# A change to a kernel

A Trainium2 kernel in raw Bass. Each change is traced through the code before it is run; then its result is given, and at the end why.

## The inputs

From the reference program:

~~~python
kernel_name = 'mk_decoder_postln_d2_seqx_r8_d99d10'
~~~

The reference program's inputs, by name, type and shape:

~~~text
x: float32 [64, 128, 128]
ctx_1024: float32 [64, 77, 128]
fside_BxSxS2_0: float32 [64, 128, 77]
mask_BxSxS2_ik1: int32 [64, 128, 77]
L0_attn_fw_Win: float32 [128, 512]
L0_attn_fw_convw: float32 [256, 4]
L0_attn_fw_convb: float32 [256]
L0_attn_fw_Wx: float32 [256, 40]
L0_attn_fw_Wdt: float32 [8, 256]
L0_attn_fw_bdt: float32 [256]
L0_attn_fw_Alog: float32 [256, 16]
L0_attn_fw_D: float32 [256]
L0_attn_fw_Wout: float32 [256, 128]
L0_attn_bw_Win: float32 [128, 512]
L0_attn_bw_convw: float32 [256, 4]
L0_attn_bw_convb: float32 [256]
L0_attn_bw_Wx: float32 [256, 40]
L0_attn_bw_Wdt: float32 [8, 256]
L0_attn_bw_bdt: float32 [256]
L0_attn_bw_Alog: float32 [256, 16]
L0_attn_bw_D: float32 [256]
L0_attn_bw_Wout: float32 [256, 128]
L0_attn_fwn_w: float32 [128]
L0_attn_fwn_b: float32 [128]
L0_attn_fin_w: float32 [128]
L0_attn_fin_b: float32 [128]
L0_attn_ff_W1: float32 [128, 256]
L0_attn_ff_b1: float32 [256]
L0_attn_ff_W2: float32 [256, 128]
L0_attn_ff_b2: float32 [128]
L0_xattn_wq_k: float32 [128, 128]
L0_xattn_wq_b: float32 [128]
L0_xattn_wk_k: float32 [128, 128]
L0_xattn_wk_b: float32 [128]
L0_xattn_wv_k: float32 [128, 128]
L0_xattn_wv_b: float32 [128]
L0_xattn_wo_k: float32 [128, 128]
L0_xattn_wo_b: float32 [128]
L0_ffn_ln1_g: float32 [128]
L0_ffn_ln1_b: float32 [128]
L0_ffn_ln2_g: float32 [128]
L0_ffn_ln2_b: float32 [128]
L0_ffn_wq: float32 [128, 128]
L0_ffn_bq: float32 [128]
L0_ffn_wk: float32 [128, 128]
L0_ffn_bk: float32 [128]
L0_ffn_wv: float32 [128, 128]
L0_ffn_bv: float32 [128]
L0_ffn_wo: float32 [128, 128]
L0_ffn_bo: float32 [128]
L0_ffn_gate_w: float32 [128, 8]
L0_ffn_gate_b: float32 [8]
L0_ffn_w1: float32 [8, 128, 512]
L0_ffn_b1: float32 [8, 512]
L0_ffn_w2: float32 [8, 512, 128]
L0_ffn_b2: float32 [8, 128]
L1_attn_Wq: float32 [128, 128]
L1_attn_Wk: float32 [128, 128]
L1_attn_Wv: float32 [128, 128]
L1_attn_Wo: float32 [128, 128]
L1_attn_qn_w: float32 [8]
L1_attn_kn_w: float32 [8]
L1_xattn_wq_w: float32 [128, 128]
L1_xattn_wq_b: float32 [128]
L1_xattn_wk_w: float32 [128, 128]
L1_xattn_wk_b: float32 [128]
L1_xattn_wv_w: float32 [128, 128]
L1_xattn_wv_b: float32 [128]
L1_xattn_wo_w: float32 [128, 128]
L1_xattn_wo_b: float32 [128]
L1_ffn_clip_x: float32 [1]
L1_ffn_clip_down: float32 [1]
L1_ffn_w_gate: float32 [352, 128]
L1_ffn_w_up: float32 [352, 128]
L1_ffn_w_down: float32 [128, 352]
~~~

## The kernel

This version passes the check below. Parts that the changes do not touch are left out, as marked.

~~~python
from contextlib import ExitStack
import numpy as np
import concourse.bass as bass
from concourse import mybir
F32 = mybir.dt.float32
BF16 = mybir.dt.bfloat16
I32 = mybir.dt.int32
ALU = mybir.AluOpType
ACT = mybir.ActivationFunctionType
AX = mybir.AxisListType
P = 128
B, S, D = 64, 128, 128
S2 = 77
H, DH = 16, 8
GB = 4
NG = B // GB
GT = GB * S
EPS = 1e-5
MASK = (125.0, 61.0 * 2 ** 17, 9.0 * 2 ** 9)
class Count:
    def __init__(self, sem, per):
        self.sem, self.per = sem, per
    def at(self, t, j=0):
        v = t * self.per + j
        return max(v, 0) if isinstance(v, int) else v
class Chain:
    def __init__(self, sem):
        self.sem, self.base, self.n = sem, 0, 0
# ... lines 29 to 49 left out
def attention(nc, const, banks, tag, x_in, x_out, wq, wk, wv, wo, scale, bq=None, bk=None, bv=None, bo=None,
              ctx=None, mask=None, gate=None, ln=None, rms=None, normed=True):
    sk = S if ctx is None else S2
    kt = GB * sk
# ... lines 54 to 56 left out
    VW = H // 2 * VC
# ... lines 58 to 60 left out
    half_pow = const["half_pow"]
    norm_at = (-8, -7)
    if rms:
        slot = {"x": -8, "qt": -7, "kt": -6, "qn": -3, "kn": -2, "v": 3}
        later = {"v": 1, "high": 0, "middle": 1, "squares": 0, "root": 1, "norm": 2}
    elif ln is not None:
# ... lines 67 to 72 left out
    nu = {u: n for n, u in enumerate(uses)}
    Q, K = ("qn", "kn") if rms else ("q", "k")
# ... lines 75 to 79 left out
    with ExitStack() as st:
        def sb(name, shape, dt=F32):
            return st.enter_context(nc.sbuf_tensor(f"{tag}_{name}", shape, dt))
        def sem(name, per=1):
            return Count(nc.alloc_semaphore(f"{tag}_{name}"), per)
# ... lines 85 to 87 left out
        bqk = sb("bqk", [P, 2])
        bvb = sb("bvb", [P, D])
        bob = sb("bob", [P, D])
        lnw = sb("lnw", [P, 2, D])
# ... lines 92 to 97 left out
        gp = sb("gp", [P, 2, GB, S2]) if gate is not None else None
        xn = sb("xn", [P, GB, D]) if ln is not None else None
# ... lines 100 to 104 left out
        qtok = sb("qtok", [P, 2, GB, D]) if rms else None
        sq = sb("sq", [P, 2, GB * D]) if rms else None
        ms = sb("ms", [P, 3, 2, GB * H]) if rms else None
        eps = sb("eps", [P, 1]) if rms else None
        Qs = sb("Qs", [P, 2, H, GT], BF16)
        Ks = sb("Ks", [P, 2, H, kt], BF16)
        vS = sb("vS", [P, 2, GB, D])
        vB = sb("vB", [P, 2, H, VT])
        sm = sb("sm", [P, 2, H, S2]) if mask is not None else None
        den = sb("den", [P, 8, H]) if gate is not None else None
        nm = sb("nm", [P, 2, 3, H])
        nmp = sb("nmp", [P, 2, PARTS, H], BF16)
        nmT = sb("nmT", [P, 2, S], BF16)
        pT = sb("pT", [P, 2, H, S])
        ou = sb("ou", [P, 2, S])
        rden = sb("rden", [P, H])
        on = sb("on", [P, D])
        oT = sb("oT", [P, S])
        r = sb("r", [P, 2, D])
        stat = sb("stat", [P, 2, 8])
# ... lines 125 to 131 stand in the diff
        s_ps = sem("parts_stored", 16 * (PARTS + 1)); s_stk = [sem(f"stack_loaded{l}", 16 * (PARTS + 1)) for l in range(2)]
        s_ln = sem("front_var", 1); s_lp = sem("front_pow", 1); s_xn = sem("front_norm", 1)
        s_neg = sem("neg_ready"); s_sq = sem("squares", 2); s_ms = sem("sums_of_squares", 2); s_rt = sem("roots"); s_qn = sem("qk_normed", 2)
        s_S = sem("scores", 4); s_Sf = sem("scores_used", 4); s_nmp = sem("max_parts"); s_T = sem("max_transposed")
# ... lines 136 to 141 left out
        s_xb = sem("residual_biased"); s_store = sem("stored"); s_bq = sem("q_bias_scaled"); s_dve = nc.alloc_semaphore(f"{tag}_dve_done")
        s_pool = nc.alloc_semaphore(f"{tag}_pool_chain")
        s_step = nc.alloc_semaphore(f"{tag}_passed")
        s_use = s_st if gate is None else s_S
        s_read = s_Sf if gate is None else s_e
# ... lines 147 to 152 stand in the diff
        o_g = x_out.rearrange("(g b) t d -> g t b d", b=GB)
        def columns(t, half, u, lo, n):
            c = 2 * half + u
            return t[:, 4 * c:4 * c + 4, u * VC + lo:u * VC + lo + n]
        def heads(t):
# ... lines 158 to 181 stand in the diff
                sp.dma_start(xp[:, par], x_g[g]).then_inc(s_xp.sem, 16)
                if ctx is not None:
                    sp.dma_start(cx[0:S2], ctx.rearrange("(g b) t d -> g t b d", b=GB)[g]).then_inc(s_xp.sem, 16)
                if mask is not None:
                    sp.dma_start(mi[:], mask.rearrange("(g b) t d -> g t b d", b=GB)[g]).then_inc(s_xp.sem, 16)
            def load_gate(g, par):
                if gate is not None:
                    sp.wait_ge(s_pg.sem, s_pg.at((g - 1) * GB))
                    sp.sem_inc(s_step, 1)
                    sp.dma_start(gp[:, par], gate.rearrange("(g b) t d -> g t b d", b=GB)[g]).then_inc(s_gp[par].sem, 16)
            def save_parts(g, par):
# ... lines 193 to 196 left out
                sp.wait_ge(s_lo.sem, s_lo.at(g, 2))
                at = 0
                for part, times in enumerate(K_TIMES):
# ... lines 200 to 205 stand in the diff
                sp.wait_ge(s_ps.sem, s_ps.at(g + 1))
                sp.wait_ge(s_use.sem, s_use.at((g - 1) * GB))
                at = 0
                for parts in K_TIMES:
                    fill(Qs[at * DH:(at + parts) * DH, par], dram_q[par, 0:parts])
                    at += parts
                fill(Ks[0:ROWS, par], dram_k[par])
            def residual(g, par):
                sp.wait_ge(s_store.sem, s_store.at((g - 1) * 16))
                sp.sem_inc(s_step, 1)
                sp.dma_start(xr[:, par], x_g[g]).then_inc(s_xr[par].sem, 16)
# ... lines 217 to 220 left out
            def turn(i, first=False, last=False):
                for l in range(2):
# ... lines 223 to 228 left out
                        store(g - 2, l)
                    if not (last and l):
                        load_gate(g + 1, 1 - l)
# ... lines 232 to 237 stand in the diff
            sp.wait_ge(s_zero.sem, NZ)
            fill_stack(0, 0)
            turn(0, first=True)
            with sp.Fori(1, TURNS - 1) as i:
                turn(i)
            turn(TURNS - 1, last=True)
            for l in range(2):
                store(NG - 2 + l, l)
# ... lines 246 to 252 stand in the diff
                ins.then_inc(s_pb.sem, 1)
            def prep(u, g, par):
                use(g, u)
                if u == "x":
                    if ln is not None:
                        pe.wait_ge(s_xn.sem, s_xn.at(g + 1))
                    else:
                        pe.wait_ge(s_xp.sem, (g + 1) * 16 * LOADS)
                    for b in range(GB):
                        src = xn[:, b, :] if ln is not None else xp[:, par, b, :]
# ... lines 263 to 279 left out
                if u == "v":
                    for b in range(GB):
                        ins = pe.matmul(bankP[0:sk, b * D:(b + 1) * D], cT[:, b * sk:(b + 1) * sk], w[:, 2, :],
                                        start=True, stop=True)
                done(ins)
            def scores(i, lb, c):
# ... lines 286 to 291 left out
                if mask is not None:
                    o = bankS[c % 2][:, 0:4 * sk].rearrange("p (h k) -> p h k", h=4)
                    for part in range(2):
                        pe.matmul(o, hide[:, part, :], hidden[:, l, q, :].unsqueeze(1).to_broadcast([P, 4, S2]),
                                  start=(part == 0), stop=False)
                for h in range(4):
                    hh = 4 * c + h
                    ins = pe.matmul(bankS[c % 2][:, h * sk:(h + 1) * sk], Qs[:, l, hh, q * S:(q + 1) * S],
                                    Ks[:, l, hh, q * sk:(q + 1) * sk], start=(mask is None), stop=(mask is None or h == 3))
                ins.then_inc(s_S.sem, 1)
            def turn_max(b, lb):
# ... lines 303 to 305 left out
                pe.transpose(bankMb[0:PARTS * H, 0:S], nmp[:, lb % 2].rearrange("p a h -> p (a h)"),
                             identb[:]).then_inc(s_T.sem, 1)
            def shifted(b, lb, c):
# ... lines 309 to 311 left out
                for h in range(4):
                    hh = 4 * c + h
                    o = bankT[c % 2][0:sk, h * S:(h + 1) * S]
                    pe.matmul(o, Ks[:, l, hh, q * sk:(q + 1) * sk], Qs[:, l, hh, q * S:(q + 1) * S],
                              start=True, stop=False)
                    ins = pe.matmul(o, sel[:, hh, 0:sk], nmT[:, lb % 2, :], start=False, stop=True)
                ins.then_inc(s_st.sem, 1)
            def turn_weights(b, lb, c):
                pe.wait_ge(s_pg.sem, s_pg.at(b, c + 1))
                pe.wait_ge(s_ev.sem, s_ev.at(b, c + 1 - 2))
                for h in range(4):
                    ins = pe.transpose(bankT[c % 2][0:sk, h * S:(h + 1) * S], sm[:, lb % 2, 4 * c + h, :], ident[:])
                ins.then_inc(s_tw.sem, 1)
            def values(b, lb, c):
# ... lines 326 to 328 left out
                if gate is not None:
# ... lines 330 to 333 left out
                for j in range(4):
                    ins = pe.matmul(bankO[j * VT:(j + 1) * VT, half * S:(half + 1) * S], vB[:, lb % 2, 4 * c + j, :],
                                    pT[:, lb % 2, 4 * c + j, :], start=(c % 2 == 0), stop=(c % 2 == 1))
# ... lines 337 to 347 left out
            def out(b):
                pe.wait_ge(s_oT.sem, s_oT.at(b + 1))
                pe.wait_ge(s_r.sem, s_r.at(b))
                if gate is None:
                    pe.wait_ge(s_nmT.sem, s_nmT.at(min(b + 4, B) if isinstance(b, int) else b + 4))
                pe.matmul(bankM[:, 0:D], oT[:], w[:, 3, :], start=True, stop=True).then_inc(s_y.sem, 1)
            def step(i, lb, c, live):
# ... lines 355 to 357 left out
                if gate is not None:
# ... lines 359 to 382 left out
                    for c in range(4):
                        step(i, lb, c, lambda k: not (first and lb < k))
                        slots(i, lb, c, last)
            for g in range(2):
# ... lines 387 to 392 stand in the diff
            turn(0, first=True)
            with pe.Fori(1, TURNS - 1) as i:
                turn(i)
            turn(TURNS - 1, last=True)
            for k in range(TAIL):
                for c in range(4):
# ... lines 399 to 408 stand in the diff
            def prep(u, g, par):
                if u == "x":
                    evac(g, "x", xT[:], bankP[:])
                if u == "c":
# ... lines 413 to 420 left out
                if u in ("q", "k", "qn", "kn"):
                    t = 0 if u[0] == "q" else 1
                    n, bias = ((GT, bq), (kt, bk))[t]
                    act.wait_ge(s_lo.sem, s_lo.at(g - 1, t + 1))
                    k = {"scale": scale} if t == 0 else {}
                    if rms:
                        k = {"scale": bqk[:, t:t + 1]}
                    elif bias is not None:
                        k["bias"] = bqk[:, t:t + 1]
                    evac(g, u, qf[:, t, 0:n], bankP[:, 0:n], **k)
            def root(g):
                act.wait_ge(s_ms.sem, s_ms.at(g + 1))
                act.wait_ge(s_qn.sem, s_qn.at(g))
                act.activation(ms[:, 1], ms[:, 0], ACT.Sqrt, scale=1.0 / DH, bias=eps[:]).then_inc(s_rt.sem, 1)
            def exp(b, lm, c):
# ... lines 436 to 438 left out
                src = bankT[c % 2][0:sk, :]
                act.activation(pT[0:sk, p, 4 * c:4 * c + 4, :].rearrange("p h t -> p (h t)"), src, ACT.Exp).then_inc(s_e.sem, 1)
# ... lines 441 to 450 left out
            def step(i, lb, c, live):
                b = 8 * i + lb
                if c == 0 and live(3):
                    act.wait_ge(s_pv.sem, s_pv.at(b - 3 + 1))
                    act.wait_ge(s_ot.sem, s_ot.at(b - 3))
                    act.activation(ou[:].rearrange("p a t -> p (a t)"), bankO[:, 0:2 * S], ACT.Copy).then_inc(s_ou.sem, 1)
                if gate is not None:
# ... lines 458 to 466 left out
                if c == 0 and live(4):
                    act.wait_ge(s_o2.sem, s_o2.at(b - 4 + 1))
                    act.wait_ge(s_y.sem, s_y.at(b - 4))
                    act.activation(oT[:], bankY[:, 0:S], ACT.Copy).then_inc(s_oT.sem, 1)
            def slots(i, lb, c, last):
# ... lines 472 to 475 left out
                if rms:
                    now, g, par = due(slot["kt"] + later["root"], 4 * (lb % GB) + c, i, lb // GB, last)
                    if now:
                        root(g)
            def turn(i, first=False, last=False):
                for lb in range(8):
# ... lines 482 to 493 stand in the diff
            turn(TURNS - 1, last=True)
            for k in range(TAIL):
                for c in range(4):
# ... lines 497 to 509 stand in the diff
                for b in range(GB):
                    ins = v.bn_stats(lst[:, b, 0:6], xp[:, par, b, :])
                ins.then_inc(ch.sem, 1)
                v.wait_ge(ch.sem, ch.next())
# ... lines 514 to 520 left out
            def front_norm(v, ch, g, par):
# ... lines 522 to 528 left out
                v.tensor_tensor(xn[:], xn[:], lnw[:, 0, :].unsqueeze(1).to_broadcast([P, GB, D]), ALU.mult).then_inc(ch.sem, 1)
                v.wait_ge(ch.sem, ch.next())
                v.sem_inc(s_xpfree.sem, 1)
                v.tensor_tensor(xn[:], xn[:], lnw[:, 1, :].unsqueeze(1).to_broadcast([P, GB, D]), ALU.add).then_inc(s_xn.sem, 1)
            def masks(v, ch, g, par):
                v.wait_ge(s_xp.sem, (g + 1) * 16 * LOADS)
                v.wait_ge(s_S.sem, s_S.at((g - 1) * GB))
                v.tensor_scalar(hidden[:, par], mi[:], 1.0, -MASK[0], ALU.subtract, ALU.mult).then_inc(s_neg.sem, 1)
            def squares(v, ch, g, t):
                v.wait_ge(s_sq.sem, s_sq.at(g, t + 1))
                v.wait_ge(s_rt.sem, s_rt.at(g))
                v.tensor_reduce(ms[:, 0, t, :].rearrange("p (b h) -> p b h", h=H),
                                sq[:, t, :].rearrange("p (b d h) -> p b h d", d=DH, h=H), AX.X, ALU.add).then_inc(s_ms.sem, 1)
            def rms_norm(v, ch, g):
# ... lines 543 to 545 left out
                for t in range(2):
                    v.wait_ge(s_pf.sem, s_pf.at(g, nu["qt" if t == 0 else "kt"] + 1))
                    q4 = qtok[:, t].rearrange("p b (d h) -> p b d h", d=DH)
                    v.tensor_tensor(q4, q4, ms[:, 2, t, :].rearrange("p (b h) -> p b h", h=H).unsqueeze(2).to_broadcast([P, GB, DH, H]), ALU.mult).then_inc(s_qn.sem, 1)
# ... lines 550 to 558 left out
            def value_rows(v, ch, g, par):
                v.wait_ge(s_pb.sem, s_pb.at(g, nu["v"] + 1))
                v.wait_ge(s_vb.sem, s_vb.at((g - 1) * GB))
                src = bankP[0:sk, :].rearrange("p (b d) -> p b d", b=GB)
                if bv is not None:
                    ins = v.tensor_tensor(vS[0:sk, par], src, bvb[0:sk, :].unsqueeze(1).to_broadcast([sk, GB, D]), ALU.add)
                else:
                    ins = v.tensor_copy(vS[0:sk, par], src)
                ins.then_inc(s_pf.sem, 1)
            work = [(slot["v"] + later["v"], value_rows), (part_slot[0] + later["high"], lambda v, ch, g, par: high(v, ch, g, 0)),
# ... lines 569 to 571 left out
            if ln is not None:
                work += [(norm_at[0], front_stats), (norm_at[1], front_norm)]
            if mask is not None:
                work += [(1, masks)]
            if rms:
# ... lines 577 to 580 left out
            def maximum(v, ch, b, lb, c):
                l, q, p = lb // GB, lb % GB, lb % 2
                v.wait_ge(s_S.sem, s_S.at(b, c + 1))
                if c == 0 and gate is None:
                    v.wait_ge(s_T.sem, s_T.at(b - 1))
                src = bankS[c % 2][:, 0:4 * sk].rearrange("p (h k) -> p h k", h=4)
# ... lines 587 to 598 left out
            def maxima_rows(v, ch, b, lm):
                v.wait_ge(s_T.sem, s_T.at(b + 1))
                v.wait_ge(s_st.sem, s_st.at(b - 1))
                v.tensor_copy(nmT[0:PARTS * H, lm % 2, :], bankMb[0:PARTS * H, 0:S]).then_inc(s_nmT.sem, 1)
            def weights_copied(v, ch, b, lm, c):
                v.wait_ge(s_tw.sem, s_tw.at(b, c + 1))
                v.wait_ge(s_pv.sem, s_pv.at(b - 2, c + 1))
                v.tensor_copy(pT[0:sk, lm % 2, 4 * c:4 * c + 4, :].rearrange("p h t -> p (h t)"), bankT[c % 2][0:sk, :]).then_inc(s_ev.sem, 1)
            def weighted(v, ch, b, lm):
# ... lines 608 to 610 left out
                if gate is not None:
                    v.wait_ge(s_e.sem, s_e.at(b + 1))
                v.reciprocal(rden[:], o[:, :, DH] if gate is None else den[:, lm, :].rearrange("p (a u j) -> p a j u", a=2, u=2)).then_inc(ch.sem, 1)
                v.wait_ge(ch.sem, ch.next())
                v.tensor_tensor(heads(on[:]), o[:, :, 0:DH], rden[:].unsqueeze(2).to_broadcast([P, H, DH]),
                                ALU.mult).then_inc(s_on.sem, 1)
            def add_residual(v, ch, b, lm, loaded, biased):
                v.wait_ge(s_y.sem, s_y.at(b + 1))
                if lm % GB == 0 and bo is None:
                    v.wait_ge(s_xr[lm // GB].sem, loaded)
                if lm % GB == 0 and bo is not None:
# ... lines 622 to 640 left out
            def step(v, ch, i, lb, c, live):
                b = 8 * i + lb
                if live(0):
                    maximum(v, ch, b, lb, c)
                    if c == 3 and gate is None:
                        split_maxima(v, ch, b, lb)
                if c == 0 and live(1) and gate is None:
                    maxima_rows(v, ch, b - 1, (lb - 1) % 8)
                if gate is not None:
# ... lines 650 to 658 left out
                    t, lm = i + (lb - 4) // 8, (lb - 4) % 8
                    add_residual(v, ch, b - 4, lm, (t + 1) * 16, 2 * t + lm // GB + 1)
            def prologue(v, ch):
# ... lines 662 to 668 stand in the diff
                    for c in range(4):
                        step(v, ch, i, lb, c, lambda k: not (first and lb < k))
                        for z, f in work:
                            now, g, par = due(z, 4 * (lb % GB) + c, i, lb // GB, last)
# ... lines 673 to 676 left out
                    for c in range(4):
                        step(v, ch, TURNS, k, c, lambda n: k < n)
            of_seq = (4 if gate is None else 1) + (2 if normed else 0)
            of_group = (4 if ln is not None else 0) + (1 if rms else 0)
# ... lines 681 to 688 stand in the diff
            n = 1
            if gate is None:
                for p in range(2):
                    for half in range(2):
# ... lines 693 to 695 left out
            if rms:
# ... lines 697 to 699 left out
            if mask is not None:
                for part in range(2):
                    pool.wait_ge(s_pool, n)
                    pool.memset(hide[:, part, :], 0.0).then_inc(s_pool, 1)
                    pool.wait_ge(s_pool, n + 1)
                    pool.affine_select(out=hide[:, part, :], in_=hide[:, part, :], compare_op=ALU.not_equal, fill=-MASK[1 + part], base=0,
                                       pattern=[[-1, P]], channel_multiplier=1).then_inc(s_pool, 1)
# ... lines 707 to 713 stand in the diff
                    pool.wait_ge(s_xn.sem, s_xn.at(g))
                    pool.tensor_tensor(lvar[:, 1, :], lvar[:, 0, :], half_pow[:, 0:GB], ALU.pow).then_inc(s_lp.sem, 1)
                else:
# ... lines 717 to 732 left out
            work = [(norm_at[0] + 1 if ln is not None else 2 if mask is not None else slot[turned] + 1, front),
# ... lines 734 to 736 left out
            def spread(i, b, lm):
# ... lines 738 to 743 left out
                src = vS[0:sk, l, q, :].rearrange("p (a j u d) -> p a u j d", a=2, u=2, d=DH)
                for half in range(2):
                    for u in range(2):
                        ins = pool.tensor_copy(columns(vB[0:sk, p], half, u, 0, DH), src[:, half, u])
                ins.then_inc(s_vb.sem, 1)
            def gated(b, lm, c, loaded):
# ... lines 750 to 753 left out
                pool.tensor_tensor(ws, ws, gp[:, lm // GB, lm % GB, :].unsqueeze(1).to_broadcast([P, 4, S2]), ALU.mult).then_inc(s_pg.sem, 1)
            def step(i, lb, c, live):
                b = 8 * i + lb
                if gate is not None:
# ... lines 758 to 761 left out
                if c == 1 and lb % GB == 0 and bo is not None and live(1):
                    t, l = (i, 0) if lb else (i - 1, 1)
                    pool.wait_ge(s_xr[l].sem, (t + 1) * 16)
                    pool.sem_inc(s_step, 1)
                    pool.tensor_tensor(xr[:, l], xr[:, l], bob[:].unsqueeze(1).to_broadcast([P, GB, D]), ALU.add).then_inc(s_xb.sem, 1)
                if c == 1 and live(1):
                    spread(i if lb else i - 1, b - 1, (lb - 1) % 8)
                if c == 0 and normed and live(5):
# ... lines 770 to 772 left out
                    pool.tensor_tensor(var[:, lm % 2, 1:2], var[:, lm % 2, 0:1], half_pow[:, 0:1], ALU.pow).then_inc(s_pw.sem, 1)
# ... lines 774 to 792 left out
def experts(nc, const, banks, x, x1, y, a):
    E, F = 8, 512
# ... lines 795 to 802 left out
    ident, half_pow = const["ident"], const["half_pow"]
    g_, b_, gw, gb, w1, b1, w2, b2 = [a["L0_ffn_" + n] for n in
                                      ("ln2_g", "ln2_b", "gate_w", "gate_b", "w1", "b1", "w2", "b2")]
    with ExitStack() as st:
        def sb(name, shape, dt=F32):
            return st.enter_context(nc.sbuf_tensor(f"moe_{name}", shape, dt))
        def sem(name, per=1):
            return Count(nc.alloc_semaphore(f"moe_{name}"), per)
# ... lines 811 to 818 left out
        lnw = sb("lnw", [P, 2])
# ... lines 820 to 852 left out
        s_wf = sem("front_weights"); s_w = sem("weights"); s_set = sem("setup"); s_pool = sem("pool_setup")
        s_x1 = [sem(f"x1_loaded{l}", 16) for l in range(2)]; s_x = [sem(f"x_loaded{l}", 16) for l in range(2)]
        s_zero = sem("rows_zeroed")
# ... lines 856 to 866 left out
        s_step = nc.alloc_semaphore("moe_passed")
        NW, NWF = 4 + E, 4
# ... lines 869 to 878 left out
        def _(sp):
            def load_w(dst, src):
                sp.dma_start(dst, src).then_inc(s_w.sem, 16)
# ... lines 882 to 892 left out
            sp.dma_start(gbs[:], gb.rearrange("(a e) -> a e", a=1).to_broadcast([P, E])).then_inc(s_wf.sem, 16)
            for n, t in enumerate((g_, b_)):
                sp.dma_start(lnw[:, n:n + 1], t.rearrange("(d a) -> d a", a=1)).then_inc(s_wf.sem, 16)
# ... lines 896 to 900 left out
            for z in range(GB):
                sp.dma_start(in_z[z], zero[:]).then_inc(s_zero.sem, 16)
            load_w(b1s[:], b1)
            load_w(b2s[:].rearrange("p e d -> p (e d)"), b2.rearrange("e d -> (e d)").rearrange("(a n) -> a n", a=1).to_broadcast([P, E * D]))
            for e in range(E):
                load_w(w1s[:, e, :], w1[e])
            for h in range(2):
                load_w(w2s[:, h * E // 2:(h + 1) * E // 2], w2[h * E // 2:(h + 1) * E // 2].rearrange("e (c f) d -> f e c d", f=P))
# ... lines 909 to 1018 left out
        def _(act):
            def normed(dst, src, g):
                for b in range(GB):
                    ins = act.activation(dst[:, b, 0:D], src[:, b, :], ACT.Identity, scale=scl[:, g, 0, b:b + 1], bias=scl[:, g, 1, b:b + 1])
# ... lines 1023 to 1037 left out
            def copied(g, l):
# ... lines 1039 to 1041 left out
                act.activation(hT[:, l, :], banks[l], ACT.Identity, scale=lnw[:, 0:1], bias=lnw[:, 1:2]).then_inc(s_hT.sem, 1)
# ... lines 1043 to 1052 left out
            def w2_copied(q, j):
# ... lines 1054 to 1057 left out
                act.activation(w2e[:, j].rearrange("p c d -> p (c d)"), w2s[:, e].rearrange("p c d -> p (c d)"), ACT.Copy).then_inc(s_w2.sem, 1)
# ... lines 1059 to 1070 left out
            act.wait_ge(s_w.sem, 16 * NW)
# ... lines 1072 to 1086 left out
        def _(dve):
# ... lines 1088 to 1106 left out
            def choose():
# ... lines 1108 to 1113 left out
                every = lambda t: t.unsqueeze(1).to_broadcast([P, TILES, E])
                each = lambda t: t.unsqueeze(2).to_broadcast([P, TILES, E])
# ... lines 1116 to 1122 left out
            def route():
# ... lines 1124 to 1133 left out
                count = upto[:, :, TILES - 1:TILES].to_broadcast([P, E, TILES])
                then(dve.tensor_tensor(place[:], count, full[:].unsqueeze(1).to_broadcast([P, E, TILES]), ALU.is_gt))
# ... lines 1136 to 1141 left out
                then(dve.tensor_tensor(place[:], place[:], used[:, 3, :].unsqueeze(2).to_broadcast([P, E, TILES]), ALU.add))
                then(dve.tensor_tensor(each(place[:]), each(place[:]), chosen, ALU.mult))
                then(dve.tensor_reduce(row[:].rearrange("p g b -> p (g b)"), all_experts(place[:]), AX.X, ALU.add))
                then(dve.tensor_tensor(of[:], used[0:1, 1, :].unsqueeze(1).to_broadcast([1, SORTED, E]),
                                       number[0:1, :].unsqueeze(2).to_broadcast([1, SORTED, E]), ALU.is_le))
# ... lines 1147 to 1155 left out
            def copied(q, l):
# ... lines 1157 to 1160 left out
                dve.tensor_scalar(hT[:, l, :], banks[l], lnw[:, 0:1], lnw[:, 1:2], ALU.mult, ALU.add).then_inc(s_hq.sem, 1)
# ... lines 1162 to 1217 left out
            dve.wait_ge(s_w.sem, 16 * NW)
# ... lines 1219 to 1231 left out
        def _(pool):
# ... lines 1233 to 1252 left out
            def powers(s_in, s_mid_, s_out, g, l):
                pool.wait_ge(s_in.sem, s_in.at(g + 1))
                pool.sem_inc(s_step, 1)
                pool.tensor_tensor(scl[:, g, 0, :], nv[:, l, 0, :], half_pow[:, 0:GB], ALU.pow).then_inc(s_mid_.sem, 1)
# ... lines 1257 to 1266 left out
            pool.wait_ge(s_zero.sem, 16 * GB)
# ... lines 1268 to 1299 left out
def mamba(nc, const, banks, x, y, a):
    DI, NS, RANK, CK, NC = 256, 16, 8, 4, 2
# ... lines 1302 to 1310 left out
    ident, half_pow = const["ident"], const["half_pow"]
# ... lines 1312 to 1334 left out
    def use(g, d, name):
        if isinstance(g, int):
# ... lines 1337 to 1358 left out
    def side(at, g, d, k):
        for what in at[d].get(k, []):
# ... lines 1361 to 1366 left out
            if not isinstance(g, int) or happens(g, d, kind):
                yield what
    with ExitStack() as st:
        def sb(name, shape, dt=F32):
            return st.enter_context(nc.sbuf_tensor(f"m_{name}", shape, dt))
        def sem(name, per=1):
            return Count(nc.alloc_semaphore(f"m_{name}"), per)
# ... lines 1374 to 1384 left out
        wo = sb("wo", [P, 2, NC, D])
# ... lines 1386 to 1417 left out
        s_w = sem("weights"); s_set = sem("setup"); s_A = sem("rates"); s_x = sem("x_loaded", 16)
# ... lines 1419 to 1421 left out
        s_u = sem("u"); s_tz = [sem(f"tanh_gate{c}") for c in range(NC)]; s_sz = sem("gate", 2); s_xd = sem("xd")
# ... lines 1423 to 1432 left out
        s_nrm = sem("normed"); s_yT = sem("sum_turned"); s_md = sem("relu", 2); s_ff = sem("ff_normed"); s_xr = [sem(f"residual_loaded{l}", 16) for l in range(2)]; s_o = sem("out")
        s_dve = nc.alloc_semaphore("m_dve_done"); s_pool = nc.alloc_semaphore("m_pool_setup")
        s_act = nc.alloc_semaphore("m_act_setup"); s_step = nc.alloc_semaphore("m_passed")
        NW = 2 * 12 + 6
# ... lines 1437 to 1449 left out
        def _(sp):
            def load_w(dst, src):
                sp.dma_start(dst, src).then_inc(s_w.sem, 16)
            def row(t, n):
                return t.rearrange("(a d) -> a d", a=1).to_broadcast([n, t.shape[0]])
            sp.dma_start(xg[:, 0], x_g[0]).then_inc(s_x.sem, 16)
            for d in range(2):
                W = lambda n: par_(pre[d] + n)
                load_w(win[:, d, :], W("Win"))
                load_w(convw[:, d * CK * DI:(d + 1) * CK * DI], row(W("convw").rearrange("c k -> (c k)"), P))
                load_w(cb[:, d, :], W("convb"))
                for lo, n, at in ((0, RANK, 0), (RANK, NS, BROW), (RANK + NS, NS, CROW)):
                    sp.wait_ge(s_set.sem, s_set.at(1))
                    load_w(wx[:, d, :, at:at + n], W("Wx").rearrange("(c p) j -> p c j", p=P)[:, :, lo:lo + n])
# ... lines 1464 to 1475 left out
            def spread_B(n, g, d):
# ... lines 1477 to 1481 left out
                sp.dma_start(Bb[:, d].rearrange("p s t -> p (s t)"),
                             Bd[d].rearrange("s t -> (s t)").rearrange("(a n) -> a n", a=1).to_broadcast([P, NS * GT])).then_inc(s_Bb[d].sem, 16)
# ... lines 1484 to 1491 left out
            def residual(g, l, turn):
                sp.wait_ge(s_store[l].sem, s_store[l].at(turn))
                sp.sem_inc(s_step, 1)
                sp.dma_start(xo[:, l], x_g[g]).then_inc(s_xr[l].sem, 16)
# ... lines 1496 to 1515 left out
        def _(pe):
            pe.wait_ge(s_w.sem, 16 * NW)
# ... lines 1518 to 1624 left out
        def _(act):
            act.wait_ge(s_w.sem, 16 * NW)
            act.wait_ge(s_set.sem, 2)
            act.activation(A[:], A[:], ACT.Exp).then_inc(s_act, 1)
            act.activation(cb[:], cb[:], ACT.Copy, scale=0.5).then_inc(s_act, 1)
            act.activation(wo[:], wo[:], ACT.Copy, scale=0.5).then_inc(s_act, 1)
            act.activation(nw[:, 1:2], nw[:, 1:2], ACT.Copy, scale=2.0).then_inc(s_act, 1)
# ... lines 1632 to 1638 left out
            def prep(at, n, d, what):
# ... lines 1640 to 1643 left out
                if what == "xT":
                    o, free = src("xT")
                    act.activation(xTp[:, :, PADS:], o.rearrange("p (b t) -> p b t", b=GB), ACT.Copy).then_inc(free, 1)
                if what in ("c0", "c1"):
# ... lines 1648 to 1650 left out
                    act.activation(cc[:, c, :], o, ACT.Identity, scale=0.5, bias=cb[:, d, c:c + 1]).then_inc(s_cc.sem, 1)
                    act.activation(tu[:, c, :], o, ACT.Tanh, scale=0.5, bias=cb[:, d, c:c + 1]).then_inc(free, 1)
                if what in ("z0", "z1"):
# ... lines 1654 to 1656 left out
                    act.activation(tz[:, c, :], o, ACT.Tanh, scale=0.5).then_inc(s_tz[c].sem, 1)
                if what == "xd":
# ... lines 1659 to 1663 left out
                    act.activation(ch_hi[CROW:, :], o[CROW:CROW + NS, :], ACT.Copy).then_inc(s_hi.sem, 1)
                    act.activation(Cs[0:NS, d, :], o[CROW:CROW + NS, :], ACT.Copy).then_inc(free, 1)
                    act.wait_ge(s_pf[7].sem, s_pf[7].at(at("xd")[1] + 1))
                    act.sem_inc(s_xd.sem, 1)
                if what == "move":
                    act.wait_ge(s_rest.sem, s_rest.at(n + 1))
                    act.activation(ch_mid[CROW:, :], ch_r[CROW:, :], ACT.Copy).then_inc(s_mid.sem, 1)
                    act.activation(Cs[32:32 + NS, d, :], ch_r[CROW:, :], ACT.Copy).then_inc(s_Csh.sem, 1)
# ... lines 1672 to 1680 left out
                if what == "exp":
                    act.wait_ge(s_ab.sem, s_ab.at(n + 1))
                    act.activation(flat(cc[:]), flat(cc[:]), ACT.Exp, scale=-1.0).then_inc(s_z.sem, 1)
# ... lines 1684 to 1688 left out
            def output(at, g, d):
# ... lines 1690 to 1692 left out
                act.activation(nrm[:, d].rearrange("p b d -> p (b d)"), banks[k], ACT.Copy).then_inc(s_pf[k].sem, 1)
# ... lines 1694 to 1698 left out
            def forward(at, g, l, what):
# ... lines 1700 to 1707 left out
                if what == "yT":
                    act.activation(yTb[:], banks[k], ACT.Identity, scale=nw[:, 0:1], bias=nw[:, 2:3])
                    act.activation(yT[:], banks[k], ACT.Identity, scale=nw[:, 0:1], bias=nw[:, 1:2]).then_inc(s_pf[k].sem, 1)
                    act.wait_ge(s_pf[k].sem, s_pf[k].at(m + 1))
                    act.sem_inc(s_yT.sem, 1)
                elif what == "f":
                    act.wait_ge(s_o.sem, s_o.at(g))
                    act.activation(ff[:].rearrange("p b d -> p (b d)"), banks[k], ACT.Copy).then_inc(s_pf[k].sem, 1)
# ... lines 1716 to 1720 left out
            def decay(n, d, k):
# ... lines 1722 to 1725 left out
                act.activation(decays[k % AHEAD], dt[:, d, c, :], ACT.Exp, scale=A[:, d, c, s:s + 1]).then_inc(s_dA.sem, 1)
# ... lines 1727 to 1751 left out
        def _(dve):
# ... lines 1753 to 1812 left out
            def forward(v, ch, at, g, l, what, turn):
# ... lines 1814 to 1817 left out
                if what == "f_affine":
                    v.wait_ge(s_ff.sem, s_ff.at(g + 1))
                    v.wait_ge(s_xr[l].sem, s_xr[l].at(turn + 1))
# ... lines 1821 to 1834 left out
            def prologue(v, ch):
                v.wait_ge(s_w.sem, 16 * NW)
# ... lines 1837 to 1877 left out
        def _(pool):
# ... lines 1879 to 1911 left out
            def power(j, n):
                pool.wait_ge(s_var[j].sem, s_var[j].at(n + 1))
                pool.tensor_tensor(ovar[:, j, 1, :], ovar[:, j, 0, :], half_pow[:, 0:GB], ALU.pow).then_inc(s_pw[j].sem, 1)
# ... lines 1915 to 1950 left out
def quantized(nc, const, banks, x, y, a):
    I = 352
    IC = 3
# ... lines 1954 to 1958 left out
    ident, identb, ones_row, half_pow = const["ident"], const["identb"], const["ones_row"], const["half_pow"]
    with ExitStack() as st:
        def sb(name, shape, dt=F32):
            return st.enter_context(nc.sbuf_tensor(f"q_{name}", shape, dt))
        def sem(name, per=1):
            return Count(nc.alloc_semaphore(f"q_{name}"), per)
# ... lines 1965 to 1971 left out
        wq = sb("wq", [P, 2 * IC, D], BF16)
# ... lines 1973 to 1999 left out
        s_ld = [sem(f"x_loaded{c}") for c in range(LC)]
        s_w = sem("weights"); s_setup = sem("setup"); s_sig = sem("sigmoid_exp"); s_wq = sem("weights_quantized")
# ... lines 2002 to 2013 left out
        NW = 7
# ... lines 2015 to 2020 left out
        def _(sp):
            def load_w(dst, src):
                sp.dma_start(dst, src).then_inc(s_w.sem, 16)
# ... lines 2024 to 2097 left out
        def _(act):
            act.wait_ge(s_w.sem, 16 * NW)
            act.activation(sig[:], clip[:], ACT.Exp, scale=-1.0).then_inc(s_sig.sem, 1)
            act.wait_ge(s_wt.sem, s_wt.at(0, 1))
            act.activation(wT[:].rearrange("p c d -> p (c d)"), bankAb[:, 0:2 * IC * P], ACT.Copy).then_inc(s_wT.sem, 1)
            act.wait_ge(s_wt.sem, s_wt.at(0, 2))
            act.activation(wdT[:, 0:2, :].rearrange("p c d -> p (c d)"), bankAb[:, 0:2 * D], ACT.Copy)
            act.activation(wdT[0:IL, 2, :], bankAb[0:IL, 2 * D:3 * D], ACT.Copy).then_inc(s_wT.sem, 1)
            act.wait_ge(s_k.sem, s_k.at(1))
            def copied(g, par):
                act.wait_ge(s_xt.sem, s_xt.at(g + 1))
                act.wait_ge(s_gu.sem, s_gu.at(g - 1))
                act.activation(xT[:, par, :], bankAb[:, 0:GT], ACT.Copy).then_inc(s_xT.sem, 1)
# ... lines 2111 to 2114 left out
            def tanh(g):
                for c in range(IC):
                    act.wait_ge(s_gu.sem, s_gu.at(g, c + 1))
                    act.wait_ge(s_h.sem, s_h.at(g - 1, c + 1))
                    act.activation(th[:, c, :], banks[2 + 2 * c], ACT.Tanh, scale=kt[:, c:c + 1]).then_inc(s_th.sem, 1)
# ... lines 2120 to 2155 left out
        def _(dve):
# ... lines 2157 to 2171 left out
            def prologue(v, ch):
                v.wait_ge(s_w.sem, 16 * NW)
                v.wait_ge(s_setup.sem, s_setup.at(1))
# ... lines 2175 to 2181 left out
                for c in range(2 * IC):
                    whole(v, ch, wq[:, c, :], wgu[:, c, :], wgu[:, c, :], winv[:, c:c + 1]).then_inc(ch.sem, 1)
# ... lines 2184 to 2245 left out
            def turn2(v, ch, i):
                last = isinstance(i, int) and i == TURNS - 1
                for l in range(2):
# ... lines 2249 to 2253 left out
                    v.tensor_tensor(r[:, l].rearrange("p (b d) -> p b d", b=GB), banks[2 + l].rearrange("p (b d) -> p b d", b=GB),
                                    dsc[:].unsqueeze(1).to_broadcast([P, GB, D]), ALU.mult).then_inc(s_yr.sem, 1)
# ... lines 2256 to 2274 left out
        def _(pool):
# ... lines 2276 to 2280 left out
            pool.sem_inc(s_setup.sem, 1)
# ... lines 2282 to 2290 left out
            def scales(g, l):
                pool.wait_ge(s_ov.sem, s_ov.at(g + 1))
                pool.sem_inc(s_step, 1)
                pool.tensor_tensor(osc[:, g, 0, :], ovar[:, l, 0, :], half_pow[:, 0:GB], ALU.pow).then_inc(s_pw.sem, 1)
# ... lines 2295 to 2309 left out
def constants(nc, st, banks):
    ident = st.enter_context(nc.sbuf_tensor("ident", [P, P], F32))
    identb = st.enter_context(nc.sbuf_tensor("identb", [P, P], BF16))
    ones_row = st.enter_context(nc.sbuf_tensor("ones_row", [1, P], F32))
    sel = st.enter_context(nc.sbuf_tensor("sel", [P, H, P], BF16))
    half_pow = st.enter_context(nc.sbuf_tensor("half_pow", [P, 4 * GB], F32))
    s = nc.alloc_semaphore("constants")
    with nc.Block() as block:
        @block.gpsimd
        def _(pool):
# ... lines 2320 to 2323 left out
            pool.memset(half_pow[:], -0.5).then_inc(s, 1)
# ... lines 2325 to 2329 left out
            for part in range(3):
                pool.affine_select(out=sel[:], in_=sel[:], compare_op=ALU.not_equal, fill=1.0, base=-part * H,
                                   pattern=[[-1, H], [0, P]], channel_multiplier=1).then_inc(s, 1)
                pool.wait_ge(s, 8 + part)
    return {"ident": ident, "identb": identb, "ones_row": ones_row, "sel": sel, "half_pow": half_pow}
def build(nc, a, out, stages="MXFNYQ"):
# ... lines 2336 to 2340 left out
    def cross0(x, y):
        attention(nc, const, banks, "x0", x, y, *of("L0_xattn_", "wq_k", "wk_k", "wv_k", "wo_k"), root8,
                  *of("L0_xattn_", "wq_b", "wk_b", "wv_b", "wo_b"), ctx=a["ctx_1024"], mask=a["mask_BxSxS2_ik1"],
                  gate=a["fside_BxSxS2_0"])
# ... lines 2345 to 2347 left out
    def attention1(x, y):
        attention(nc, const, banks, "a1", x, y, *of("L1_attn_", "Wq", "Wk", "Wv", "Wo"), DH ** -0.5,
                  rms=of("L1_attn_", "qn_w", "kn_w"))
# ... lines 2351 to 2402 left out
~~~

## The check

Each version is built for the chip and then run in the instruction-level simulator with its race detector on. The run must end, and the outputs must be finite and agree with the reference within bounds. A version can fail by a data race, a semaphore race, a deadlock, NaN or inf, wrong values, a read of memory that it has not written, or a refusal by the build. The simulator fills memory that was never written with NaN and refuses most reads of bytes that still belong to an earlier tile. The race detector takes semaphore waits and drains, with what follows from them, as order. Queue order serves between TensorE's matmuls and transposes, except in the row-tile case below; on another engine it does not order a compute instruction's write after an earlier compute instruction's read, whatever the distance. It also counts as data races, when nothing orders them, two engines on one PSUM bank and 32-partition quadrant, reads included; two matmuls from different row tiles of one tiling mode into one bank and quadrant; and two Pool instructions in which different Q7 cores both read or both write the same 16 partitions, the cores being counted from each operand's start partition. A wait on an engine's compute instruction covers its earlier compute instructions. Most reads of SBUF or PSUM bytes last written under another tensor's name are refused, padding included.

## Change 1, to the kernel above

~~~diff
--- before.py
+++ after.py
@@ -125,7 +125,7 @@
         var = sb("var", [P, 2, 2])
         lst = sb("lst", [P, GB, 8]) if ln is not None else None
         lvar = sb("lvar", [P, 2, GB]) if ln is not None else None
-        s_w = sem("weights"); s_setup = sem("setup"); s_zero = sem("zeroed"); s_xp = sem("x_loaded"); s_xr = [sem(f"residual_loaded{l}", 16) for l in range(2)]
+        s_w = sem("weights"); s_setup = sem("setup"); s_zero = sem("zeroed"); s_zero1 = sem("second_stacks_zeroed"); s_xp = sem("x_loaded"); s_xr = [sem(f"residual_loaded{l}", 16) for l in range(2)]
         s_xpfree = sem("x_used"); s_pb = sem("proj_written", NU); s_pf = sem("proj_evacuated", NU)
         s_hi = sem("hi_ready", 2); s_r1 = sem("rest1_ready", 2)
         s_mid = sem("mid_ready", 2); s_lo = sem("lo_ready", 2)
@@ -147,6 +147,7 @@
         bankS, bankT, bankO, bankP, bankM, bankY = banks[0:2], banks[2:4], banks[4], banks[5], banks[6], banks[7]
         bankMb = bankM.bitcast(BF16)
         NZ = 2 + (gate is None) + (sk < P)
+        zeros = half_pow[:, 0:1].unsqueeze(1).to_broadcast([P, H, GT // 2])
         NW = sum(1 for t in (bq, bk, bv, bo) if t is not None) + 4 + (2 if ln is not None else 0) + (2 if rms else 0)
         block = st.enter_context(nc.Block())
         x_g = x_in.rearrange("(g b) t d -> g t b d", b=GB)
@@ -158,24 +159,24 @@
             return t.rearrange("p (h d) -> p h d", h=H)
         @block.sync
         def _(sp):
-            n = 0
             def load_w(dst, src):
                 sp.dma_start(dst, src).then_inc(s_w.sem, 16)
-            for j, t in enumerate((wq, wk, wv, wo)):
-                load_w(w[:, j, :], t)
-            for j, t in enumerate((bq, bk)):
-                if t is not None:
-                    load_w(bqk[:, j:j + 1], t.rearrange("(d a) -> d a", a=1))
-            if rms:
-                for j, t in enumerate(rms):
-                    load_w(bqk[:, j:j + 1], t)
-            if bv is not None:
-                load_w(bvb[:], bv.rearrange("(a d) -> a d", a=1).to_broadcast([P, D]))
-            if bo is not None:
-                load_w(bob[:], bo.rearrange("(a d) -> a d", a=1).to_broadcast([P, D]))
-            if ln is not None:
-                for j, t in enumerate(ln):
-                    load_w(lnw[:, j, :], t.rearrange("(a d) -> a d", a=1).to_broadcast([P, D]))
+            def load_weights():
+                if ln is not None:
+                    for j, t in enumerate(ln):
+                        load_w(lnw[:, j, :], t.rearrange("(a d) -> a d", a=1).to_broadcast([P, D]))
+                for j, t in enumerate((wq, wk, wv, wo)):
+                    load_w(w[:, j, :], t)
+                for j, t in enumerate((bq, bk)):
+                    if t is not None:
+                        load_w(bqk[:, j:j + 1], t.rearrange("(d a) -> d a", a=1))
+                if rms:
+                    for j, t in enumerate(rms):
+                        load_w(bqk[:, j:j + 1], t)
+                if bv is not None:
+                    load_w(bvb[:], bv.rearrange("(a d) -> a d", a=1).to_broadcast([P, D]))
+                if bo is not None:
+                    load_w(bob[:], bo.rearrange("(a d) -> a d", a=1).to_broadcast([P, D]))
             def load_x(g, par):
                 sp.wait_ge(s_xpfree.sem, s_xpfree.at(g))
                 sp.sem_inc(s_step, 1)
@@ -200,6 +201,8 @@
                     save(dram_k[par, at:at + times], qp[:, 1, part:part + 1, 0:kt].to_broadcast([P, times, kt]))
                     at += times
             def fill_stack(g, par):
+                if isinstance(g, int) and g == 1:
+                    sp.wait_ge(s_zero1.sem, 2)
                 def fill(stack_rows, parts):
                     sp.dma_start(stack_rows.rearrange("p h t -> p (h t)"),
                                  parts.rearrange("a (d h) t -> (a d) (h t)", d=DH)).then_inc(s_stk[par].sem, 16)
@@ -232,6 +235,7 @@
                         fill_stack(g + 1, 1 - l)
                     residual(g, l)
             load_x(0, 0)
+            load_weights()
             load_x(1, 1)
             load_gate(0, 0)
             save_parts(0, 0)
@@ -246,7 +250,6 @@
             sp.wait_ge(s_store.sem, NG * 16)
         @block.tensor
         def _(pe):
-            pe.wait_ge(s_w.sem, 16 * NW)
             def use(g, u):
                 pe.wait_ge(s_pf.sem, s_pf.at(g, nu[u]))
             def done(ins):
@@ -387,6 +390,8 @@
                 for u in uses:
                     if g == 0 or slot[u] < 0:
                         prep(u, g, g)
+                    if g == 0 and u == "x":
+                        pe.wait_ge(s_w.sem, 16 * NW)
             pe.wait_ge(s_zero.sem, NZ)
             if mask is not None:
                 pe.wait_ge(s_setup.sem, 1)
@@ -399,10 +404,13 @@
                     step(TURNS, k, c, lambda n: k < n)
         @block.scalar
         def _(act):
-            act.wait_ge(s_w.sem, 16 * NW)
-            if rms or bq is not None:
-                act.activation(bqk[:, 0:1], bqk[:, 0:1], ACT.Copy, scale=scale).then_inc(s_bq.sem, 1)
-                act.wait_ge(s_bq.sem, 1)
+            def clear_queries(par, zeroed):
+                act.activation(Qs[:, par].bitcast(F32), zeros, ACT.Copy, scale=0.0).then_inc(zeroed, 1)
+            def scale_bias():
+                act.wait_ge(s_w.sem, 16 * NW)
+                if rms or bq is not None:
+                    act.activation(bqk[:, 0:1], bqk[:, 0:1], ACT.Copy, scale=scale).then_inc(s_bq.sem, 1)
+                    act.wait_ge(s_bq.sem, 1)
             def evac(g, u, dst, src, **k):
                 act.wait_ge(s_pb.sem, s_pb.at(g, nu[u] + 1))
                 act.activation(dst, src, ACT.Identity, **k).then_inc(s_pf.sem, 1)
@@ -482,12 +490,19 @@
                     for c in range(4):
                         step(i, lb, c, lambda k: not (first and lb < k))
                         slots(i, lb, c, last)
+            clear_queries(0, s_zero.sem)
             for g in range(2):
                 for u in uses:
                     if rms and u == "qn":
+                        if g == 0:
+                            act.wait_ge(s_setup.sem, 1)
                         root(g)
                     if u != "v" and (g == 0 or slot[u] < 0):
                         prep(u, g, g)
+                    if g == 0 and u == "x":
+                        scale_bias()
+                if g == 0:
+                    clear_queries(1, s_zero1.sem)
             turn(0, first=True)
             with act.Fori(1, TURNS - 1) as i:
                 turn(i)
@@ -497,13 +512,7 @@
                     step(TURNS, k, c, lambda n: k < n)
         @block.vector
         def _(dve):
-            dve.memset(Ks[:], 0.0).then_inc(s_zero.sem, 1)
-            if gate is None:
-                dve.memset(nmT[:], 0.0).then_inc(s_zero.sem, 1)
-            if sk < P:
-                dve.memset(pT[:], 0.0).then_inc(s_zero.sem, 1)
-            dve.wait_ge(s_w.sem, 16 * NW)
-            dve.wait_ge(s_setup.sem, 1)
+            dve.memset(Ks[:, 0], 0.0).then_inc(s_zero.sem, 1)
             def front_stats(v, ch, g, par):
                 v.wait_ge(s_xp.sem, (g + 1) * 16 * LOADS)
                 v.wait_ge(s_xn.sem, s_xn.at(g))
@@ -662,7 +671,15 @@
                 for g in range(2):
                     for z, f in work:
                         if g == 0 or z < 0:
+                            if g == 0 and f is (front_norm if ln is not None else value_rows):
+                                v.wait_ge(s_w.sem, 16 * NW)
                             f(v, ch, g, g)
+                    if g == 0:
+                        if gate is None:
+                            v.memset(nmT[:], 0.0).then_inc(s_zero.sem, 1)
+                        if sk < P:
+                            v.memset(pT[:], 0.0).then_inc(s_zero.sem, 1)
+                        v.memset(Ks[:, 1], 0.0).then_inc(s_zero1.sem, 1)
             def turn(v, ch, i):
                 first, last = isinstance(i, int) and i == 0, isinstance(i, int) and i == TURNS - 1
                 for lb in range(8):
@@ -681,8 +698,6 @@
             looped(dve, s_dve, TURNS, 8 * of_seq + 2 * of_group, prologue, turn, tail)
         @block.gpsimd
         def _(pool):
-            pool.wait_ge(s_w.sem, 16 * NW)
-            pool.sem_inc(s_step, 1)
             ins = pool.memset(vB[:], 0.0)
             ins.then_inc(s_pool, 1)
             pool.wait_ge(s_pool, 1)
@@ -707,7 +722,6 @@
                     n += 2
             pool.wait_ge(s_pool, n)
             pool.nop().then_inc(s_setup.sem, 1)
-            pool.memset(Qs[:], 0.0).then_inc(s_zero.sem, 1)
             def front(g):
                 if ln is not None:
                     pool.wait_ge(s_ln.sem, s_ln.at(g + 1))
~~~

### Trace

1. Hunks in order.
- Hunk 1 adds semaphore `s_zero1`.
- Hunk 2 adds `zeros`, a broadcast view of `half_pow`.
- Hunk 3 moves the weight DMAs into `load_weights`, with `lnw` first.
- Hunk 4 adds a wait of `s_zero1` >= 2 to `fill_stack` for integer g == 1.
- Hunk 5 calls `load_weights()` between `load_x(0, 0)` and `load_x(1, 1)`.
- Hunks 6 and 7 move PE's `s_w` wait to after prep "x" of group 0.
- Hunk 8 gives ACT `clear_queries` and `scale_bias`. Hunk 9 calls them and adds ACT's `s_setup` wait before `root(0)`.
- Hunk 10 cuts DVE's opening to `Ks[:, 0]` and drops its `s_w` and `s_setup` waits. Hunk 11 puts `s_w`, `nmT`, `pT` and `Ks[:, 1]` into the prologue.
- Hunks 12 and 13 drop Pool's `s_w` wait with its `sem_inc`, and the `Qs` memset.

2. Is the count `NZ = 2 + (gate is None) + (sk < P)` still met? The increments of `s_zero` are ACT `clear_queries(0, s_zero.sem)` 1, DVE `Ks[:, 0]` 1, `nmT` if gate is None, and `pT` if sk < 128. Self attention gives 3 = NZ and the gated one with S2 = 77 gives 3 = NZ. Each wait asks for the full total, so no subset can meet it. For `s_zero1` the increments are ACT 1 and DVE 1, and the wait is 2.

3. Are the operands of the clear legal? `Qs[:, par]` is [128, 16, 512] bf16, which as F32 is [128, 16, 256]. `zeros` is [P, 1, 1] broadcast to [P, 16, 256], since GT // 2 = 256. The counts agree. The start is a multiple of par * 16 * 512 * 2 = 16384 bytes, so it is 4-byte aligned as far as the offset goes. Both operands are in SBUF, which ACT reads and writes. The input -0.5 times 0.0 gives a signed zero: word 0x80000000 at worst, whose bf16 halves are 0 and -0.0. Both are numeric zeros against zero rows of `Ks`. `half_pow` is written by `memset(half_pow[:], -0.5)` in the constants block, before these blocks, under its own name. The bytes of `Qs` are written under the name `Qs`. The builder's handling of a widening bitcast and of two broadcast dims at once is not printed elsewhere, so a small doubt stays.

4. Can SP's `wait_ge(s_zero.sem, NZ)` now hang, given that `nmT`/`pT` come after all of DVE's group-0 work? SP's order is load_x(0), weights, load_x(1), load_gate(0), save_parts(0), then the wait. DVE's g = 0 work needs `s_xp` from load_x(0), `s_w`, and products of PE and ACT. `load_x(1, 1)` waits `s_xpfree` >= 1. With ln that comes from `front_norm` of g = 0, which needs `s_w`, and the weights are issued ahead of that wait. `value_rows(0)` waits `s_pb`, and `s_vb.at(-4)` clamps to 0. PE for g = 0 needs `s_w` and ACT's evacuations, while its own `s_zero` wait comes after both groups. Nothing printed in group 0 needs a filled stack. DVE's memsets precede its g = 1 work, so a g = 1 item waiting for stored parts waits only for `save_parts(0, 0)`, which SP issues before its `s_zero` wait. No cycle appears in the printed lines.

5. Can `s_zero1` hang or be skipped? In `turn(0, first=True)` with l = 0 the call is `fill_stack(g + 1, 1 - l)`, that is g = 1, par = 1, an integer, so the wait is emitted. For l = 1 it is g = 2 with par 0, no wait. The Fori starts at i = 1, so its fills are for groups 3 and above on par 1, behind the first one on the same SP queue. ACT issues `clear_queries(1)` and DVE `Ks[:, 1]` after g = 0 and before any g = 1 work, so neither needs the first stack. The last turn needs nothing.

6. Does PE read `Qs[:, 1]` or `Ks[:, 1]` rows beyond the filled ones before they are zero? Its old cover was `s_zero`, which no longer includes par 1. The fill of par 1 increments `s_stk[1]` and is issued after `s_zero1` >= 2, so any reader that waits on `s_stk[1]` inherits the clears. That wait in `scores` lies in lines left out; without it the DMA data itself would have been unordered in the passing version. The DMA writes of rows 0:ROWS after the clears are ordered by the same wait.

7. The later `nmT` and `pT` memsets: could they overlap other writes? `maxima_rows` waits `s_T`, raised by a PE transpose after PE's `wait_ge(s_zero.sem, NZ)`. ACT's `Exp` into `pT` follows PE output issued after the same wait, and `weights_copied` waits `s_tw`, also from PE after it. Every such write therefore follows the memsets' completion.

8. Who reads weights before `s_w`?
- PE: prep "x" is a transpose using `ident` and `xn` or `xp`; `w` is read by later uses, past the new wait. The order of `uses` is left out; the rms slots put x first at -8.
- ACT: `bqk` is scaled after `wait_ge(s_w.sem, 16 * NW)` and self-ordered by `s_bq`; the evac of x takes no bias.
- DVE: `lnw` first in `front_norm`, behind the wait when ln is given; otherwise `bvb` in `value_rows`, likewise. `front_stats` and `masks` read only `xp` and `mi`.
- Pool: only `bob`, in the `xr` addition. It waits `s_xr[l]`, whose DMA SP issues after `save_parts` waited `s_lo.at(0, 2)`. Those low parts follow evacuations by ACT, issued after ACT's `s_w` wait. That chain closes the read.

9. What did the removed `s_setup` wait on DVE cover? Pool's setup writes `vB`, `hide` and, for rms, hidden lines that should hold `eps`. Printed DVE code reads none of these. `eps` is read by ACT in `root`, formerly ordered through DVE and `s_ms`; now `act.wait_ge(s_setup.sem, 1)` stands before `root(0)`, and later roots follow on that queue. PE keeps its wait for `hide`. The increment is on a nop, which the Trainium skill says is not a completion signal, but `pool.wait_ge(s_pool, n)` just before it covers the engine instructions.

10. Removing Pool's `Qs` memset leaves `Qs` written by ACT in two halves, and both are issued in each call. Pool's `vB` memset touches nothing loaded by the weight DMAs. The deleted `s_step` increment has no printed waiter.

11. Do chain counts shift? The new memsets in `prologue` increment `s_zero` and `s_zero1`, not `ch.sem`, so the constant `8 * of_seq + 2 * of_group` is untouched. One semaphore more per call: the total cannot be formed, since the lines that allocate and perhaps free them are partly left out.

12. Weighing: no unordered access, miscount or cycle was found. The riskiest new access is the second half of the stacks, cleared late by ACT and DVE, and it is closed by `sp.wait_ge(s_zero1.sem, 2)` ahead of the first fill of par 1. Remaining doubt sits with the builder on the broadcast and bitcast operand, and with hidden `uses` orders. The forecast is that the version passes.

Verdict before the run: it passes the check (chance of passing: 84 in 100).

### Result

The version passed the check. It also gave the right result on a Trainium2 chip.

## Why change 1 passed

A near version failed with a data race:

~~~text
RaceCondition: Single-core race (core 0)
READ(a1_eps) without proper synchronization with prior op WRITE(a1_eps) which is Pool instruction #2580, but this READ is only synchronized with Pool instructions through #2570.
Prior Instruction I-29551 :  PL Memset wait:S[a1_pool_chain]>=9 out=[dt.float32@a1_eps_set:[[1, 128], [1, 1]]] mode=Const constant=872415232  update:S[a1_pool_chain]++1
Current Instruction I-27456 : ACT Activation wait:S[a1_qk_normed]>=0 out=[dt.float32@a1_ms_set+128:[[384, 128], [1, 128]]] in=[dt.float32@a1_ms_set:[[384, 128], [1, 128]], dt.float32@a1_eps_set:[[1, 128], [1, 1]], 0.125, 0] func=ActivationFunctionType.Sqrt  update:S[a1_roots]++1
~~~

From that version to this one:

~~~diff
--- before.py
+++ after.py
@@ -495,4 +495,6 @@
                 for u in uses:
                     if rms and u == "qn":
+                        if g == 0:
+                            act.wait_ge(s_setup.sem, 1)
                         root(g)
                     if u != "v" and (g == 0 or slot[u] < 0):
@@ -679,5 +681,4 @@
                             v.memset(pT[:], 0.0).then_inc(s_zero.sem, 1)
                         v.memset(Ks[:, 1], 0.0).then_inc(s_zero1.sem, 1)
-                        v.wait_ge(s_setup.sem, 1)
             def turn(v, ch, i):
                 first, last = isinstance(i, int) and i == 0, isinstance(i, int) and i == TURNS - 1
~~~

The easiest place to break is `eps`, which Pool sets in its setup. ACT reads it in `root`: `act.activation(ms[:, 1], ms[:, 0], ACT.Sqrt, scale=1.0 / DH, bias=eps[:])`. Before the change, DVE waited `s_setup` after its opening memsets and before the rest of its work, so its `s_ms` increments carried that order to ACT. The change takes the wait off DVE's start. The replacement is `act.wait_ge(s_setup.sem, 1)` before `root(0)`. Pool raises `s_setup` only after `pool.wait_ge(s_pool, n)`, which covers its setup memsets, and later roots stand behind the wait on ACT's queue.

The near version had `v.wait_ge(s_setup.sem, 1)` after DVE's group-0 work and no ACT wait. The sums that released `root(0)` were then made before DVE had waited for Pool. The message names that pair: the Pool Memset I-29551 writing `a1_eps`, and the ACT Sqrt I-27456, whose `S[a1_qk_normed]>=0` fits g = 0. ACT was ordered with Pool only through #2570, and the write is #2580. The deciding rule comes from the check and the message: a cross-engine read needs a wait that reaches the write.

The half-stack clears hold through `sp.wait_ge(s_zero1.sem, 2)`, met by one ACT and one DVE increment.

The trace in hindsight. The forecast was right. Step 9 decided it: it named `eps`, its old order through DVE and `s_ms`, and the new ACT wait. Step 12 ranked the second stack half as riskiest, while the near run failed at `eps`; that is a matter of ranking. Step 6 rested on left-out waits in `scores`, step 8 on the unseen order of `uses`, step 9 on the unseen write of `eps`, and step 11 on unseen allocations. The result settles step 3's doubt about the bitcast and broadcast operand, and step 11's about the semaphore total, for this build. The printed message confirms that Pool memsets `a1_eps`.

To carry over. When a setup wait is moved or dropped on one engine, list the other engines that got their order to the setup's writes through it, and check that each first reader, such as ACT's `root(0)` on `eps`, has a wait that still reaches the write.
